# A change to a kernel

A Trainium2 kernel in Tile. Each change is traced through the code before it is run; then its result is given, and at the end why.

## The inputs

From the reference program:

~~~python
kernel_name = 'mk_perceiver_d1_seqx_r4_7f30c4'
~~~

The reference program's inputs, by name, type and shape:

~~~text
x: float32 [16, 64, 256]
ctx_1024: float32 [16, 1024, 256]
L0_xattn_cos: float32 [1024, 32]
L0_xattn_sin: float32 [1024, 32]
L0_xattn_ln_lat_g: float32 [256]
L0_xattn_ln_lat_b: float32 [256]
L0_xattn_ln_ctx_g: float32 [256]
L0_xattn_ln_ctx_b: float32 [256]
L0_xattn_Wq: float32 [256, 1024]
L0_xattn_Wkv: float32 [256, 2048]
L0_xattn_Wo: float32 [1024, 256]
L0_xattn_bo: float32 [256]
L0_attn_Wqkv: float32 [768, 256]
L0_attn_bqkv: float32 [768]
L0_attn_Wout: float32 [256, 256]
L0_attn_bout: float32 [256]
L0_attn_proj: float32 [16, 16, 64]
L0_ffn_Wg: float32 [256, 8]
L0_ffn_W1: float32 [8, 256, 1024]
L0_ffn_b1: float32 [8, 1024]
L0_ffn_W2: float32 [8, 1024, 256]
L0_ffn_b2: float32 [8, 256]
~~~

## The kernel

This version passes the check below. Parts that the changes do not touch are left out, as marked.

~~~python
from contextlib import ExitStack
import concourse.bass as bass
import concourse.tile as tile
from concourse import mybir
from concourse.bass import ds
from concourse.masks import make_identity
F32 = mybir.dt.float32
F32R = mybir.dt.float32r
F16 = mybir.dt.float16
AF = mybir.ActivationFunctionType
U32 = mybir.dt.uint32
I32 = mybir.dt.int32
ALU = mybir.AluOpType
AX = mybir.AxisListType
P = 128
D = 256
S = 1024
NT = 64
H = 16
DFF = 1024
NE = 8
PAY = 258
WS = 64.0
EMAX = 59874.14171519782
EMIN = 1.670170079024566e-05
class Ker:
    def __init__(self, ctx, tc, a, nb):
        self.tc, self.nc, self.a, self.nb = tc, tc.nc, a, nb
        self.ng = nb // 2
        self.cp = ctx.enter_context(tc.tile_pool(name="cp", bufs=1))
        self.dr = ctx.enter_context(tc.tile_pool(name="dr", bufs=2, space=bass.MemoryType.DRAM))
        self.pp = ctx.enter_context(tc.tile_pool(name="pp", bufs=2, space=bass.MemoryType.PSUM))
        nc = self.nc
        self.ident = self.cp.tile([P, P], F32, name="ident")
        make_identity(nc, self.ident)
        self.mhalf = self.cp.tile([P, 8], F32, name="mhalf")
        nc.gpsimd.memset(self.mhalf, -0.5)
        self.ones1 = self.cp.tile([1, P], F32, name="ones1")
        nc.gpsimd.memset(self.ones1, 1.0)
        self.x = {}
    def split(self, hi, lo, src, scale=1.0):
        nc = self.nc
        h = hi.bitcast(F32) if hi.dtype == F32R else hi
        nc.scalar.activation(hi, src, AF.Copy, scale=scale)
        if scale == 1.0:
            nc.vector.tensor_tensor(lo, src, h, ALU.subtract)
        else:
            nc.vector.scalar_tensor_tensor(lo, src, scale, h, ALU.mult, ALU.subtract)
    def rsig(self, pool, mv, n, tag):
        nc = self.nc
        v = pool.tile([P, n], F32, name=f"rv{tag}", tag=f"rv{tag}")
        nc.vector.tensor_scalar(v, mv[:, :, 1], 1e-5, None, ALU.add)
        r = pool.tile([P, n], F32, name=f"rr{tag}", tag=f"rr{tag}")
        nc.gpsimd.tensor_tensor(r, v, self.mhalf[:, :n], ALU.pow)
        nb = pool.tile([P, n], F32, name=f"rn{tag}", tag=f"rn{tag}")
        nc.vector.scalar_tensor_tensor(nb, mv[:, :, 0], -1.0, r, ALU.mult, ALU.mult)
        return r, nb
    def lnorm(self, pool, x, tag):
        nc = self.nc
        st = pool.tile([P, 6], F32, name=f"st{tag}", tag=f"st{tag}")
        nc.vector.bn_stats(st, x)
        mv = pool.tile([P, 1, 2], F32, name=f"mv{tag}", tag=f"mv{tag}")
        nc.vector.bn_aggr(mv[:, 0], st)
        r, nb = self.rsig(pool, mv, 1, tag)
        y = pool.tile([P, D], F32, name=f"y{tag}", tag=f"y{tag}")
        nc.vector.tensor_scalar(y, x, r, nb, ALU.mult, ALU.add)
        return y
    def transpose256(self, y):
        t = self.pp.tile([P, 2, P], F32, name="tr", tag="m")
        for kt in range(2):
            self.nc.tensor.transpose(t[:, kt], y[:, kt * P:(kt + 1) * P], self.ident)
        return t
    def weights(self, wp):
        nc, a, tc = self.nc, self.a, self.tc
        self.ct = wp.tile([P, S], F32, name="ct")
        self.sn = wp.tile([P, S], F32, name="sn")
        self.wkh = wp.tile([P, 2, 1024], F16, name="wkh")
        self.wkl = wp.tile([P, 2, 1024], F16, name="wkl")
        self.wvh = wp.tile([P, 2, 1024], F16, name="wvh")
        self.wvl = wp.tile([P, 2, 1024], F16, name="wvl")
        self.woh = wp.tile([P, 8, D], F16, name="woh")
        self.wol = wp.tile([P, 8, D], F16, name="wol")
        self.wq = wp.tile([P, 2, 1024], F32, name="wq")
        self.wqkv = wp.tile([P, 2, 768], F32, name="wqkv")
        self.wout = wp.tile([P, 2, D], F32, name="wout")
        self.proj = wp.tile([P, 2, 4, P], F32, name="proj")
        self.cols = wp.tile([P, 16], F32, name="cols")
        self.bo = wp.tile([P, D], F32, name="bo")
        self.bv = wp.tile([P, D], F32, name="bv")
# ... lines 90 to 133 stand in the diff
        self.x[g] = x
        nc.sync.dma_start(x, self.a["x"][g * P:(g + 1) * P, :])
        y = self.lnorm(sp, x, "a")
        y = self.lnorm(sp, y, "a")
        nc.gpsimd.tensor_tensor(x, x, self.bo, ALU.add)
        t = self.transpose256(y)
        latT = sp.tile([P, 2, P], F32, name="latT", tag="tT", bufs=2)
        for kt in range(2):
            nc.vector.tensor_scalar(latT[:, kt], t[:, kt], self.cols[:, 4 + kt:5 + kt],
                                    self.cols[:, 6 + kt:7 + kt], ALU.mult, ALU.add)
        yield
        for hf in range(2):
            ps = pp.tile([P, 4, P], F32, name="qps", tag="m")
            for i in range(4):
                for kt in range(2):
                    nc.tensor.matmul(ps[:, i], self.wq[:, kt, (hf * 4 + i) * P:(hf * 4 + i + 1) * P],
                                     latT[:, kt], start=(kt == 0), stop=(kt == 1))
            for b2 in range(2):
                qt = sp.tile([P, 4, 2, NT], F32, name="qbd", tag="qbd", bufs=5)
                nc.vector.tensor_tensor(
                    qt,
                    ps[:, :, b2 * NT:(b2 + 1) * NT].unsqueeze(2).broadcast_to([P, 4, 2, NT]),
                    self.hmask.unsqueeze(1).unsqueeze(3).broadcast_to([P, 4, 2, NT]),
                    ALU.mult)
                self.q[(2 * g + b2, hf)] = qt
            yield
    def zprep(self, b):
        nc, sp, pp, a = self.nc, self.sp, self.pp, self.a
        src = a["ctx"][b].rearrange("(p t) d -> p t d", t=8)
        for j in range(4):
            if j % 2 == 0:
                zth = sp.tile([P, 2, 512], F16, name="zth", tag="zth", bufs=3)
                ztl = sp.tile([P, 2, 512], F16, name="ztl", tag="ztl", bufs=3)
                self.zt[(b, j // 2)] = (zth, ztl)
            c = sp.tile([P, 2, D], F32, name="c", tag="c", bufs=4)
            nc.sync.dma_start(c, src[:, 2 * j:2 * j + 2, :])
            st = sp.tile([P, 2, 6], F32, name="cst", tag="cst")
            mv = sp.tile([P, 2, 2], F32, name="cmv", tag="cmv")
            for i in range(2):
                nc.vector.bn_stats(st[:, i], c[:, i])
                nc.vector.bn_aggr(mv[:, i], st[:, i])
            r, nb = self.rsig(sp, mv, 2, "c")
            for i in range(2):
                nc.gpsimd.tensor_scalar(c[:, i], c[:, i], r[:, i:i + 1], nb[:, i:i + 1],
                                        ALU.mult, ALU.add)
            nc.gpsimd.memset(c[:, :, 0:1], 1.0)
            yield
            t = pp.tile([P, 2, 2, P], F32, name="ztp", tag="m")
            for kt in range(2):
                for i in range(2):
                    nc.tensor.transpose(t[:, kt, i], c[:, i, kt * P:(kt + 1) * P], self.ident)
            dst = slice(j % 2 * 2 * P, (j % 2 * 2 + 2) * P)
            tf = t.rearrange("p k i s -> p k (i s)")
            nc.scalar.activation(zth[:, :, dst], tf, AF.Copy)
            nc.vector.tensor_tensor(ztl[:, :, dst], tf, zth[:, :, dst], ALU.subtract)
            self.c[(b, j)] = c
            yield
    def zsplit(self, b):
        nc, sp = self.nc, self.sp
        for j in range(4):
            c = self.c.pop((b, j))
            zh = sp.tile([P, 2, D], F32R, name="zh", tag="zh", bufs=5)
            zl = sp.tile([P, 2, D], F32R, name="zl", tag="zl", bufs=5)
            nc.scalar.activation(zh, c, AF.Copy)
            nc.gpsimd.tensor_tensor(zl, c, zh.bitcast(F32), ALU.subtract)
            self.z[(b, j)] = (zh, zl)
            yield
    def akeys(self, u):
        nc, sp, pp = self.nc, self.sp, self.pp
        b, hf = divmod(u, 2)
        for sc in range(2):
            zth, ztl = self.zt[(b, sc)]
            cs = slice(sc * 512, (sc + 1) * 512)
            for mp in range(2):
                k1 = sp.tile([P, 2, 512], F32, name="k1", tag="k1", bufs=6)
                qq = sp.tile([P, 2, 512], F32, name="qq", tag="qq", bufs=2)
                self.k[(u, sc, mp)] = k1
                for mi in range(2):
                    m = hf * 4 + mp * 2 + mi
                    ms = slice(m * P, (m + 1) * P)
                    ps = pp.tile([P, 512], F32, name="kps", tag="k")
                    n = 0
                    for w, zs in ((self.wkh, (zth, ztl)), (self.wkl, (zth,))):
                        for kt in range(2):
                            for z in zs:
                                nc.tensor.matmul(ps, w[:, kt, ms], z[:, kt],
                                                 start=(n == 0), stop=(n == 5))
                                n += 1
                    nc.vector.tensor_tensor(k1[:, mi], ps, self.ct[:, cs], ALU.mult)
                    nc.vector.tensor_tensor(qq[:, mi], ps, self.sn[:, cs], ALU.mult)
                    if mi == 1:
                        nc.gpsimd.dma_start(k1[0:64], qq[64:128], accum_op=ALU.add)
                        nc.gpsimd.dma_start(k1[64:128], qq[0:64], accum_op=ALU.add)
                    yield
    def bscore(self, u, st):
        nc, sp, pp = self.nc, self.sp, self.pp
        b, hf = divmod(u, 2)
        q = self.q[(b, hf)]
        ps = pp.tile([P, 512], F32, name="sps", tag="s")
        for i in range(4):
            k1 = self.k[(u, st // 4, i // 2)]
            nc.tensor.matmul(ps[:, i * P:(i + 1) * P], k1[:, i % 2, (st % 4) * P:(st % 4 + 1) * P],
# ... lines 236 to 243 left out
    def cacc(self, u, st):
        nc, sp, pp = self.nc, self.sp, self.pp
# ... lines 246 to 256 left out
    def epi(self, u):
        nc, sp, pp = self.nc, self.sp, self.pp
        b, hf = divmod(u, 2)
        g, b2 = divmod(b, 2)
# ... lines 261 to 271 left out
        oh = sp.tile([P, 2, 512], F16, name="oh", tag="oh", bufs=1)
        ol = sp.tile([P, 2, 512], F16, name="ol", tag="ol", bufs=1)
        self.split(oh, ol, of)
        yield
        ps = pp.tile([P, 4, NT], F32, name="vps", tag="m")
        for i in range(4):
            n = 0
            for w, os_ in ((self.wvh, (oh, ol)), (self.wvl, (oh,))):
                for kt in range(2):
                    for o in os_:
                        for h2 in range(2):
                            hl = 2 * i + h2
                            hc = (hf * 8 + hl) * 64
                            nc.tensor.matmul(ps[h2 * 64:(h2 + 1) * 64, i], w[:, kt, hc:hc + 64],
                                             o[:, kt, hl * NT:(hl + 1) * NT],
                                             start=(n == 0), stop=(n == 5))
                        n += 1
        if (b2, hf) == (0, 0):
            self.ath = sp.tile([P, 8, P], F16, name="ath", tag="ath")
            self.atl = sp.tile([P, 8, P], F16, name="atl", tag="atl")
        dst = (slice(None), slice(hf * 4, hf * 4 + 4), slice(b2 * NT, (b2 + 1) * NT))
        self.split(self.ath[dst], self.atl[dst], ps, 1.0 / WS)
        yield
        if (b2, hf) == (1, 1):
            ps = pp.tile([P, D], F32, name="wops", tag="m")
            n = 0
            for i in range(8):
                for at, w in ((self.ath, self.woh), (self.ath, self.wol), (self.atl, self.woh)):
# ... lines 300 to 302 left out
            nc.vector.scalar_tensor_tensor(x, ps, 1.0 / WS, x, ALU.mult, ALU.add)
            yield
            self.lo.append(self.linattn(g))
    def linattn(self, g):
        nc, sp, pp = self.nc, self.sp, self.pp
        x = self.x[g]
        y = self.lnorm(sp, x, "a")
        nc.gpsimd.tensor_tensor(x, x, self.bout, ALU.add)
# ... lines 311 to 313 left out
        yield
        ps = pp.tile([P, 4, P], F32, name="qkps", tag="m")
        for m in range(4):
            for kt in range(2):
                nc.tensor.matmul(ps[:, m], self.wqkv[:, kt, m * P:(m + 1) * P], yT[:, kt],
                                 start=(kt == 0), stop=(kt == 1))
        qk = sp.tile([P, 4, P], F32, name="qk", tag="qk", bufs=1)
        for m in range(4):
            nc.vector.tensor_scalar(qk[:, m], ps[:, m], self.cols[:, 8 + m:9 + m], None, ALU.add)
        ps = pp.tile([P, D], F32, name="vvps", tag="m")
        for kt in range(2):
            nc.tensor.matmul(ps, yT[:, kt], self.wqkv[:, kt, 512:768], start=(kt == 0), stop=(kt == 1))
        va = sp.tile([P, H, 17], F32, name="va", tag="va", bufs=1)
        nc.vector.tensor_tensor(va[:, :, 0:16], ps.rearrange("p (h d) -> p h d", d=16),
                                self.bv.rearrange("p (h d) -> p h d", d=16), ALU.add)
        nc.gpsimd.memset(va[:, :, 16:17], 1.0)
        yield
        cps = pp.tile([P, H, 17], F32, name="cps", tag="m")
        for hg in range(2):
            f = []
            for w in range(2):
                ps = pp.tile([P, 4, P], F32, name="fps", tag="m")
                for i in range(4):
                    nc.tensor.matmul(ps[:, i], self.proj[:, hg, i], qk[:, 2 * w + hg], start=True, stop=True)
                ft = sp.tile([P, 4, P], F32, name="ft", tag="ft", bufs=2)
                nc.scalar.activation(ft, ps, AF.Relu)
                f.append(ft)
            yield
            for hq in range(2):
                ps = pp.tile([P, 4, P], F32, name="atps", tag="m")
                for i in range(4):
                    pr, r0 = i, hq * 64
                    nc.tensor.matmul(ps[:, i], f[1][r0:r0 + 64, pr], f[0][r0:r0 + 64, pr],
                                     start=True, stop=True)
                am = sp.tile([P, 4, P], F32, name="am", tag="am", bufs=1)
                nc.vector.tensor_tensor(am, ps, self.cmask.unsqueeze(1).broadcast_to([P, 4, P]), ALU.mult)
# ... lines 350 to 352 left out
                yield
        nr = sp.tile([P, H, 1], F32, name="nr", tag="nr", bufs=1)
        nc.vector.tensor_scalar(nr, cps[:, :, 16:17], 1e-6, None, ALU.add)
        nc.vector.reciprocal(nr, nr)
        co = sp.tile([P, H, 16], F32, name="co", tag="co", bufs=1)
        nc.vector.tensor_tensor(co, cps[:, :, 0:16], nr.broadcast_to([P, H, 16]), ALU.mult)
        t = self.transpose256(co.rearrange("p h d -> p (h d)"))
        cT = sp.tile([P, 2, P], F32, name="cT", tag="tT", bufs=2)
        nc.scalar.copy(cT, t)
        yield
        ps = pp.tile([P, D], F32, name="lops", tag="m")
        for kt in range(2):
            nc.tensor.matmul(ps, cT[:, kt], self.wout[:, kt], start=(kt == 0), stop=(kt == 1))
        nc.vector.tensor_tensor(x, ps, x, ALU.add)
        yield
        yield from self.gate(g)
    def attention(self):
        tc = self.tc
        nu = 2 * self.nb
        self.c, self.q, self.z, self.zt, self.k, self.p = {}, {}, {}, {}, {}, {}
        with tc.tile_pool(name="wp", bufs=1) as wp:
# ... lines 374 to 387 stand in the diff
                def step(q):
                    while q:
                        try:
                            next(q[0])
                            return True
                        except StopIteration:
                            q.pop(0)
                    return False
                for u in range(nu + 1):
                    b, hf = divmod(u, 2)
                    ak = self.akeys(u + 1) if u + 1 < nu else iter(())
                    zp = iter(())
                    if b + 1 < self.nb:
                        zp = self.zsplit(b + 1) if hf else self.zprep(b + 1)
                    if u % 4 == 1 and u // 4 + 1 < self.ng:
                        qp = self.qprep(u // 4 + 1)
                    for st in range(8):
                        if u < nu:
                            self.bscore(u, st)
                        next(zp, None)
                        next(ak, None)
                        cu, cst = divmod(u * 8 + st - LAG, 8)
                        if 0 <= cu < nu:
# ... lines 411 to 417 stand in the diff
                        if not step(hi) or st % 2:
                            step(self.lo)
                for _ in ws:
                    pass
                while step(hi) or step(self.lo):
                    pass
                self.table(sp)
# ... lines 425 to 460 stand in the diff
        pay = sp.tile([P, 2, PAY], F32, name="pay", tag="pay", bufs=1)
        y = self.lnorm(sp, x, "a")
        for j in range(2):
            nc.gpsimd.tensor_copy(pay[:, j, :D], y)
            nc.gpsimd.tensor_scalar(pay[:, j, D + 1:D + 2], self.tid, 1.0, float(g * P), ALU.mult, ALU.add)
        t = self.transpose256(y)
        yT = sp.tile([P, 2, P], F32, name="yT", tag="tT", bufs=2)
        nc.scalar.copy(yT, t)
        yield
        ps = pp.tile([P, NE], F32, name="gps", tag="m")
        for kt in range(2):
            nc.tensor.matmul(ps, yT[:, kt], self.wg[:, kt], start=(kt == 0), stop=(kt == 1))
        lg = sp.tile([P, NE], F32, name="lg", tag="lg")
        nc.vector.tensor_copy(lg, ps)
        m8 = sp.tile([P, 8], F32, name="m8", tag="m8")
        nc.vector.max(m8, lg)
        ix = sp.tile([P, 8], U32, name="ix", tag="ix")
        nc.vector.max_index(ix, m8, lg)
        df = sp.tile([P, 1], F32, name="df", tag="df")
        nc.vector.tensor_tensor(df, m8[:, 1:2], m8[:, 0:1], ALU.subtract)
# ... lines 481 to 483 left out
        nc.vector.tensor_scalar(w[:, 0:1], e, 1.0, None, ALU.add)
        nc.vector.reciprocal(w[:, 0:1], w[:, 0:1])
        nc.vector.tensor_tensor(w[:, 1:2], e, w[:, 0:1], ALU.mult)
        nc.vector.tensor_scalar(pay[:, :, D], w, 1.0 / WS, None, ALU.mult)
# ... lines 488 to 490 left out
        for j in range(2):
            nc.vector.tensor_scalar(m[:, j], self.io[:, 0], ixf[:, j:j + 1], None, ALU.is_equal)
        mm = sp.tile([P, NE], F32, name="mm", tag="mm")
        nc.vector.tensor_tensor(mm, m[:, 0], m[:, 1], ALU.add)
        yield
        ps = pp.tile([P, NE], F32, name="rps", tag="m")
        nc.tensor.matmul(ps, self.tri, mm, start=True, stop=False)
        nc.tensor.matmul(ps, self.ones, self.msum, start=False, stop=True)
        rk = sp.tile([P, 1, NE], F32, name="rk", tag="rk")
        nc.vector.tensor_tensor(rk[:, 0], ps, self.io[:, 1], ALU.add)
        rr = sp.tile([P, 2, NE], F32, name="rr_", tag="rr_")
        nc.vector.tensor_tensor(rr, m, rk.broadcast_to([P, 2, NE]), ALU.mult)
        sf = sp.tile([P, 2], F32, name="sf", tag="sf")
        nc.vector.tensor_reduce(sf, rr, AX.X, ALU.add)
        si = [sp.tile([P, 1], U32, name=f"si{j}", tag=f"si{j}") for j in range(2)]
        for j in range(2):
            nc.vector.tensor_copy(si[j], sf[:, j:j + 1])
        nc.vector.tensor_tensor(self.msum, self.msum, mm, ALU.add)
        for j in range(2):
            nc.gpsimd.indirect_dma_start(self.buf, bass.IndirectOffsetOnAxis(ap=si[j], axis=0),
                                         pay[:, j], None)
        gw = sp.tile([P, NE], F32, name="gw", tag="gw")
        nc.vector.tensor_scalar(gw, m[:, 0], w[:, 0:1], None, ALU.mult)
        nc.vector.scalar_tensor_tensor(gw, m[:, 1], w[:, 1:2], gw, ALU.mult, ALU.add)
        yield
        t = pp.tile([P, P], F32, name="gtr", tag="m")
        nc.tensor.transpose(t[:NE], gw, self.ident)
        gT = sp.tile([NE, P], F32, name="gT", tag="gT")
        nc.vector.tensor_copy(gT, t[:NE])
        ps = pp.tile([P, D], F32, name="b2ps", tag="m")
        nc.tensor.matmul(ps, gT, self.b2, start=True, stop=True)
        nc.vector.tensor_tensor(x, ps, x, ALU.add)
        nc.sync.dma_start(self.a["out"][g * P:(g + 1) * P, :], x)
# ... lines 524 to 529 stand in the diff
                if q < 4:
                    kt, c = divmod(q, 2)
                    src = a["w1"][e, kt * P:(kt + 1) * P, c * 512:(c + 1) * 512]
                    dst = wf
                else:
                    f = 2 * (q - 4)
                    src = a["w2"][e, f * P:(f + 2) * P, :].rearrange("(f p) d -> p f d", p=P)
                    dst = wf.rearrange("p (f d) -> p f d", f=2)
                nc.sync.dma_start(dst, src)
                wo = sp.tile([P, 2, 512], F16, name="wo2", tag="wo2", bufs=2)
                self.split(wo[:, 0], wo[:, 1], wf, WS)
                nc.sync.dma_start(self.wd[e, :, q * 1024:(q + 1) * 1024],
# ... lines 542 to 548 stand in the diff
        nc.vector.tensor_copy(c[:, :, 0], ps[0:1])
        k = self.tc_
        b = sp.tile([1, NE, NE], F32, name="tb", tag="tb", bufs=1)
        nc.vector.tensor_tensor(b, c.broadcast_to([1, NE, NE]),
                                k[:, 0:64].rearrange("p (e r) -> p e r", e=NE), ALU.is_gt)
        t = sp.tile([1, 1, NE], F32, name="tt", tag="tt", bufs=1)
        nc.vector.tensor_reduce(t[:, 0], b, AX.X, ALU.add)
        nc.vector.tensor_tensor(b, t.broadcast_to([1, NE, NE]),
# ... lines 557 to 632 stand in the diff
        k = Ker(ctx, tc, a, nb)
        k.moe_setup()
        k.attention()
        k.moe()
def _layout(**i):
    import numpy as np
    f = lambda n: np.ascontiguousarray(np.asarray(i[n], dtype=np.float32))
    x, ctx = f("x"), f("ctx_1024")
    nb = x.shape[0]
    r = {}
    r["x"] = x.reshape(nb * NT, D)
    r["ctx"] = ctx
    for n in ("cos", "sin"):
        t = f("L0_xattn_" + n)
        t = t.reshape(P, 8, 32).transpose(2, 1, 0).reshape(32, S)
        r[n] = np.tile(t, (4, 1))
    perm = np.array([(2 * m + h2) * 64 + hf * 32 + j
                     for m in range(8) for hf in range(2) for h2 in range(2) for j in range(32)])
    wkv = f("L0_xattn_Wkv")
    r["wk"] = wkv[:, :1024][:, perm]
    r["wv"] = wkv[:, 1024:]
    r["wq"] = f("L0_xattn_Wq")[:, perm]
    r["wo"] = f("L0_xattn_Wo")
    r["bo"] = f("L0_xattn_bo")
    r["wqkv"] = f("L0_attn_Wqkv").T
    r["wout"] = f("L0_attn_Wout").T
    bq = f("L0_attn_bqkv")
    r["bv"] = bq[512:]
    r["bout"] = f("L0_attn_bout")
    pr = f("L0_attn_proj")
    pj = np.zeros((P, 2, 4, P), np.float32)
    for h in range(H):
        hl = h % 8
        pj[hl * 16:(hl + 1) * 16, h // 8, hl // 2, (hl % 2) * 64:(hl % 2 + 1) * 64] = pr[h]
    r["proj"] = pj
    col = lambda v: v.reshape(-1, P).T
    cg = f("L0_xattn_ln_ctx_g")
    r["gc0"] = cg[0:1]
    r["cols"] = np.concatenate(
        [col(cg), col(f("L0_xattn_ln_ctx_b")), col(f("L0_xattn_ln_lat_g")),
         col(f("L0_xattn_ln_lat_b")), col(bq[:512]), np.zeros((P, 4), np.float32)], axis=1)
    hm = np.zeros((P, 2), np.float32)
    for p in range(P):
        hm[p, (p // 32) % 2] = 0.125
# ... lines 677 to 689 stand in the diff
    r["w2"] = f("L0_ffn_W2")
    r["b1"] = f("L0_ffn_b1").reshape(NE, 8, P).transpose(0, 2, 1)
    r["b2"] = f("L0_ffn_b2")
    return {k: np.ascontiguousarray(v) for k, v in r.items()}
def kernel(**inputs):
    import numpy as np
    import concourse.bacc as bacc
    from concourse.bass_utils import run_bass_kernel_spmd as run
    nb = inputs["x"].shape[0]
    nc = bacc.Bacc("TRN2", target_bir_lowering=False, num_devices=1)
    arrays, args = {}, {}
    for name, v in _layout(**inputs).items():
        arrays[f"in_{name}_dram"] = v
        args[name] = nc.dram_tensor(f"in_{name}_dram", v.shape, mybir.dt.from_np(v.dtype),
                                    kind="ExternalInput").ap()
    args["out"] = nc.dram_tensor("out_0_dram", (nb * NT + P, D), F32, kind="ExternalOutput").ap()
# ... lines 706 to 708 left out
    return np.asarray(r.results[0]["out_0_dram"])[:nb * NT].reshape(nb, NT, D)
~~~

## The check

Each version is built for the chip and then run in the instruction-level simulator with its race detector on. The run must end, and the outputs must be finite and agree with the reference within bounds. A version can fail by a data race, a semaphore race, a deadlock, NaN or inf, wrong values, a read of memory that it has not written, or a refusal by the build. The simulator fills memory that was never written with NaN and refuses most reads of bytes that still belong to an earlier tile. Tile gives a tile its slot at its first write; tiles of one tag take their slots in the order in which the code first writes them, while other ready work may be reordered; a deadlock over slots is found when the kernel is built.

## Change 1, to the kernel above

~~~diff
--- before.py
+++ after.py
@@ -90,44 +90,61 @@
         self.bout = wp.tile([P, D], F32, name="bout")
         self.hmask = wp.tile([P, 2], F32, name="hmask")
         self.cmask = wp.tile([P, P], F32, name="cmask")
-        with tc.tile_pool(name="wtmp", bufs=2) as tp:
-            nc.scalar.dma_start(self.cols, a["cols"])
-            nc.sync.dma_start(self.hmask, a["hmask"])
-            for ap, row in ((self.bo, "bo"), (self.bv, "bv"), (self.bout, "bout")):
-                nc.scalar.dma_start(ap, a[row].partition_broadcast(P))
-            nc.sync.dma_start(self.ct, a["cos"])
-            nc.sync.dma_start(self.sn, a["sin"])
-            nc.vector.tensor_scalar(self.ct, self.ct, 1.0 / WS, None, ALU.mult)
-            nc.vector.tensor_scalar(self.sn[0:64], self.sn[0:64], 1.0 / WS, None, ALU.mult)
-            nc.vector.tensor_scalar(self.sn[64:128], self.sn[64:128], -1.0 / WS, None, ALU.mult)
-            nc.sync.dma_start(self.wq, a["wq"].rearrange("(k p) n -> p k n", p=P))
-            g0 = tp.tile([P, 1], F32, name="g0", tag="g0")
-            nc.scalar.dma_start(g0, a["gc0"].partition_broadcast(P))
-            for src, hi, lo in (("wk", self.wkh, self.wkl), ("wv", self.wvh, self.wvl)):
-                w = tp.tile([P, 2, 1024], F32, name="w", tag="w")
-                nc.sync.dma_start(w, a[src].rearrange("(k p) n -> p k n", p=P))
-                r0 = tp.tile([P, 1024], F32, name="r0", tag="r0")
-                nc.scalar.dma_start(r0, a[src][0:1, :].squeeze(0).partition_broadcast(P))
-                nc.vector.tensor_scalar(r0, r0, g0, None, ALU.mult)
-                w2 = tp.tile([P, 2, 1024], F32, name="w2", tag="w2")
-                for kt in range(2):
-                    nc.vector.scalar_tensor_tensor(
-                        w2[:, kt], w[:, kt], self.cols[:, kt:kt + 1], r0, ALU.mult, ALU.subtract)
-                for half in range(2):
-                    ps = self.pp.tile([P, 512], F32, name="bw", tag="m")
-                    for kt in range(2):
-                        nc.tensor.matmul(ps[0:1], self.cols[:, 2 + kt:3 + kt],
-                                         w[:, kt, half * 512:(half + 1) * 512],
-                                         start=(kt == 0), stop=(kt == 1))
-                    nc.vector.tensor_copy(w2[0:1, 0, half * 512:(half + 1) * 512], ps[0:1])
-                self.split(hi, lo, w2, WS)
-            w = tp.tile([P, 8, D], F32, name="wo_", tag="w")
-            nc.sync.dma_start(w, a["wo"].rearrange("(k p) n -> p k n", p=P))
-            self.split(self.woh, self.wol, w, WS)
-            nc.sync.dma_start(self.wqkv, a["wqkv"].rearrange("(k p) n -> p k n", p=P))
-            nc.sync.dma_start(self.wout, a["wout"].rearrange("(k p) n -> p k n", p=P))
-            nc.sync.dma_start(self.proj, a["proj"])
-            nc.sync.dma_start(self.cmask, a["cmask"])
+        nc.scalar.dma_start(self.cols, a["cols"])
+        self.g0 = wp.tile([P, 1], F32, name="g0")
+        nc.scalar.dma_start(self.g0, a["gc0"].partition_broadcast(P))
+    def kv_weights(self, src, hi, lo, c):
+        nc, sp, a = self.nc, self.sp, self.a
+        cs = slice(c * 512, (c + 1) * 512)
+        w = sp.tile([P, 2, 512], F32, name="w", tag="k1", bufs=6)
+        nc.sync.dma_start(w, a[src][:, cs].rearrange("(k p) n -> p k n", p=P))
+        r0 = sp.tile([P, 512], F32, name="r0", tag="p", bufs=2)
+        nc.scalar.dma_start(r0, a[src][0:1, cs].squeeze(0).partition_broadcast(P))
+        nc.vector.tensor_scalar(r0, r0, self.g0, None, ALU.mult)
+        w2 = sp.tile([P, 2, 512], F32, name="w2", tag="qq", bufs=2)
+        for kt in range(2):
+            nc.vector.scalar_tensor_tensor(
+                w2[:, kt], w[:, kt], self.cols[:, kt:kt + 1], r0, ALU.mult, ALU.subtract)
+        ps = self.pp.tile([P, 512], F32, name="bw", tag="m")
+        for kt in range(2):
+            nc.tensor.matmul(ps[0:1], self.cols[:, 2 + kt:3 + kt], w[:, kt],
+                             start=(kt == 0), stop=(kt == 1))
+        nc.vector.tensor_copy(w2[0:1, 0], ps[0:1])
+        self.split(hi[:, :, cs], lo[:, :, cs], w2, WS)
+    def tables(self):
+        nc, a = self.nc, self.a
+        nc.scalar.dma_start(self.ct, a["cos"])
+        nc.scalar.dma_start(self.sn, a["sin"])
+        nc.vector.tensor_scalar(self.ct, self.ct, 1.0 / WS, None, ALU.mult)
+        nc.vector.tensor_scalar(self.sn[0:64], self.sn[0:64], 1.0 / WS, None, ALU.mult)
+        nc.vector.tensor_scalar(self.sn[64:128], self.sn[64:128], -1.0 / WS, None, ALU.mult)
+    def q_weights(self):
+        nc, a = self.nc, self.a
+        nc.scalar.dma_start(self.hmask, a["hmask"])
+        nc.scalar.dma_start(self.bo, a["bo"].partition_broadcast(P))
+        for hf in range(2):
+            nc.scalar.dma_start(self.wq[:, :, hf * 512:(hf + 1) * 512],
+                                a["wq"][:, hf * 512:(hf + 1) * 512].rearrange("(k p) n -> p k n", p=P))
+    def late_weights(self):
+        nc, sp, a = self.nc, self.sp, self.a
+        for c in range(2):
+            self.kv_weights("wv", self.wvh, self.wvl, c)
+            yield
+        for c in range(2):
+            w = sp.tile([P, 4, D], F32, name="wo_", tag="k1", bufs=6)
+            cs = slice(c * 4, c * 4 + 4)
+            nc.sync.dma_start(w, a["wo"][c * 512:(c + 1) * 512].rearrange("(k p) n -> p k n", p=P))
+            self.split(self.woh[:, cs], self.wol[:, cs], w, WS)
+            yield
+        for ap, row in ((self.bv, "bv"), (self.bout, "bout")):
+            nc.sync.dma_start(ap, a[row].partition_broadcast(P))
+        nc.sync.dma_start(self.wqkv, a["wqkv"].rearrange("(k p) n -> p k n", p=P))
+        nc.sync.dma_start(self.wout, a["wout"].rearrange("(k p) n -> p k n", p=P))
+        yield
+        nc.sync.dma_start(self.proj, a["proj"])
+        nc.sync.dma_start(self.cmask, a["cmask"])
+        self.moe_consts()
+        yield
     def qprep(self, g):
         nc, sp, pp = self.nc, self.sp, self.pp
         x = sp.tile([P, D], F32, name="x", tag="x", bufs=3)
@@ -374,14 +391,25 @@
             self.weights(wp)
             with tc.tile_pool(name="sp", bufs=2) as sp:
                 self.sp = sp
-                for _ in self.zprep(0):
-                    pass
-                for _ in self.zsplit(0):
+                self.kv_weights("wk", self.wkh, self.wkl, 0)
+                zp = self.zprep(0)
+                for _ in range(4):
+                    next(zp)
+                self.tables()
+                ak = self.akeys(0)
+                for _ in range(2):
+                    next(ak)
+                self.q_weights()
+                for _ in zp:
                     pass
                 for _ in self.qprep(0):
                     pass
-                for _ in self.akeys(0):
+                for _ in ak:
                     pass
+                self.kv_weights("wk", self.wkh, self.wkl, 1)
+                for _ in self.zsplit(0):
+                    pass
+                lw, bi = self.late_weights(), self.bufinit()
                 hi, self.lo, qp = [], [], iter(())
                 ws = self.wsplit()
                 LAG = 2
@@ -411,7 +439,9 @@
                             self.cacc(cu, cst)
                             if cst == 7:
                                 hi.append(self.epi(cu))
-                        if st % 4 == 2:
+                        if u == 0:
+                            next(lw, None)
+                        elif next(bi, 0) == next(bi, 0) == 0 and st % 3 == 1:
                             next(ws, None)
                         if st % 2 == 1:
                             next(qp, None)
@@ -425,36 +455,40 @@
     def moe_setup(self):
         nc, a, cp = self.nc, self.a, self.cp
         n = self.ng * P
-        self.R = n
-        self.ntile = 2 * self.ng + NE - 1
+        self.R = max(n, 2 * P)
+        self.nx = max(2 * self.ng - 4, 8)
         dr1 = self.dr
         self.buf = dr1.tile([NE * self.R + P, PAY], F32, name="buf", bufs=1)
-        self.wd = dr1.tile([NE, P, 8192], F16, name="wd", bufs=1)
+        self.wd = dr1.tile([NE, P, 8192 + 16], F16, name="wd", bufs=1)
         self.wg = cp.tile([P, 2, NE], F32, name="wg")
-        nc.scalar.dma_start(self.wg, a["wg"].rearrange("(k p) n -> p k n", p=P))
         self.b2 = cp.tile([NE, D], F32, name="b2")
-        nc.scalar.dma_start(self.b2, a["b2"])
         self.io = cp.tile([P, 2, NE], F32, name="io")
-        nc.scalar.dma_start(self.io, a["iota"].partition_broadcast(P))
         self.tri = cp.tile([P, P], F32, name="tri")
-        nc.scalar.dma_start(self.tri, a["tri"])
         self.ones = cp.tile([P, P], F32, name="ones")
+        self.tid = cp.tile([P, 1], F32, name="tid")
+        self.msum = cp.tile([P, NE], F32, name="msum")
+        self.tc_ = cp.tile([1, 128 + NE * (self.nx + 1)], F32, name="tc_")
         nc.gpsimd.memset(self.ones, 1.0)
-        self.tid = cp.tile([P, 1], F32, name="tid")
-        nc.scalar.dma_start(self.tid, a["tid"])
-        self.msum = cp.tile([P, NE], F32, name="msum")
         nc.gpsimd.memset(self.msum, 0.0)
-        self.tc_ = cp.tile([1, 128 + NE * self.ntile], F32, name="tc_")
-        nc.scalar.dma_start(self.tc_, a["tabc"])
-        with self.tc.tile_pool(name="zp", bufs=1) as zp:
-            z = zp.tile([P, 4, PAY], F32, name="zrow")
-            nc.gpsimd.memset(z, 0.0)
-            nc.gpsimd.tensor_scalar(z[:, :, D + 1:D + 2], z[:, :, D + 1:D + 2], self.tid, float(n),
-                                    ALU.add, ALU.add)
-            for r in range(0, NE * self.R, 4 * P):
-                nc.sync.dma_start(self.buf[r:r + 4 * P].rearrange("(t p) d -> p t d", p=P), z)
-            nc.sync.dma_start(self.buf[NE * self.R:], z[:, 0])
-            nc.sync.dma_start(a["out"][n:n + P, :], z[:, 0, :D])
+    def moe_consts(self):
+        nc, a = self.nc, self.a
+        nc.sync.dma_start(self.wg, a["wg"].rearrange("(k p) n -> p k n", p=P))
+        nc.sync.dma_start(self.b2, a["b2"])
+        nc.sync.dma_start(self.io, a["iota"].partition_broadcast(P))
+        nc.sync.dma_start(self.tri, a["tri"])
+        nc.sync.dma_start(self.tc_, a["tabc"])
+    def bufinit(self):
+        nc, a, n = self.nc, self.a, self.ng * P
+        nc.sync.dma_start(self.tid, a["tid"])
+        z = self.sp.tile([P, 2, PAY], F32, name="zrow", tag="pay", bufs=1)
+        nc.gpsimd.memset(z, 0.0)
+        nc.gpsimd.tensor_scalar(z[:, :, D + 1:D + 2], self.tid.unsqueeze(1).broadcast_to([P, 2, 1]),
+                                1.0, float(n), ALU.mult, ALU.add)
+        nc.sync.dma_start(a["out"][n:n + P, :], z[:, 0, :D])
+        for r in range(0, NE * self.R + P, 2 * P):
+            m = min(2, (NE * self.R + P - r) // P)
+            nc.sync.dma_start(self.buf[r:r + m * P].rearrange("(t p) d -> p t d", p=P), z[:, :m])
+            yield
     def gate(self, g):
         nc, sp, pp = self.nc, self.sp, self.pp
         x = self.x.pop(g)
@@ -524,6 +558,9 @@
         yield
     def wsplit(self):
         nc, sp, a = self.nc, self.sp, self.a
+        b1 = sp.tile([P, NE, 8], F32, name="b1s", tag="b1s", bufs=1)
+        nc.sync.dma_start(b1, a["b1"].rearrange("e p f -> p e f"))
+        nc.sync.dma_start(self.wd[:, :, 8192:].rearrange("e p f -> p e f"), b1.bitcast(F16))
         for e in range(NE):
             for q in range(8):
                 wf = sp.tile([P, 512], F32, name="wf", tag="wf", bufs=2)
@@ -542,7 +579,8 @@
                                   wo.rearrange("p h n -> p (h n)"))
                 yield
     def table(self, sp):
-        nc, pp, NTL = self.nc, self.pp, self.ntile
+        nc, pp, nx = self.nc, self.pp, self.nx
+        n1 = nx + 1
         ps = pp.tile([P, NE], F32, name="nps", tag="m")
         nc.tensor.matmul(ps, self.ones, self.msum, start=True, stop=True)
         c = sp.tile([1, NE, 1], F32, name="tcn", tag="tcn", bufs=1)
@@ -557,76 +595,97 @@
                                 k[:, 64:128].rearrange("p (e r) -> p e r", e=NE), ALU.mult)
         ce = sp.tile([1, 1, NE], F32, name="ce", tag="ce", bufs=1)
         nc.vector.tensor_reduce(ce[:, 0], b, AX.X, ALU.add)
-        d = sp.tile([1, NTL, NE], F32, name="td", tag="td", bufs=1)
+        d = sp.tile([1, n1, NE], F32, name="td", tag="td", bufs=1)
         ki = k[:, 128:].rearrange("p (i e) -> p i e", e=NE)
-        nc.vector.tensor_tensor(d, ce.broadcast_to([1, NTL, NE]), ki, ALU.is_le)
-        ei = sp.tile([1, NTL], F32, name="ei", tag="ei", bufs=1)
+        nc.vector.tensor_tensor(d, ce.broadcast_to([1, n1, NE]), ki, ALU.is_le)
+        ei = sp.tile([1, n1], F32, name="ei", tag="ei", bufs=1)
         nc.vector.tensor_reduce(ei, d, AX.X, ALU.add)
-        nc.vector.tensor_tensor(d, d, t.broadcast_to([1, NTL, NE]), ALU.mult)
-        st = sp.tile([1, NTL], F32, name="st_", tag="st_", bufs=1)
+        nc.vector.tensor_tensor(d, d, t.broadcast_to([1, n1, NE]), ALU.mult)
+        st = sp.tile([1, n1], F32, name="st_", tag="st_", bufs=1)
         nc.vector.tensor_reduce(st, d, AX.X, ALU.add)
-        ri = sp.tile([1, NTL], F32, name="ri", tag="ri", bufs=1)
+        ri = sp.tile([1, n1], F32, name="ri", tag="ri", bufs=1)
         nc.vector.tensor_tensor(ri, ki[:, :, 0], st, ALU.subtract)
-        nc.vector.tensor_scalar(ri, ri, float(P), None, ALU.mult)
+        nc.vector.tensor_scalar(ri, ri, float(P), float(2 * P), ALU.mult, ALU.add)
         nc.vector.scalar_tensor_tensor(ri, ei, float(self.R), ri, ALU.mult, ALU.add)
         nc.vector.tensor_scalar(ri, ri, float(NE * self.R), None, ALU.min)
+        self.tab = self.cp.tile([1, 2, n1], I32, name="tab")
+        nc.vector.tensor_copy(ri[:, nx:], ce[:, 0, NE - 1:])
         nc.vector.tensor_scalar(ei, ei, float(NE - 1), None, ALU.min)
-        self.tab = self.cp.tile([1, 2, NTL], I32, name="tab")
         nc.vector.tensor_copy(self.tab[:, 0], ei)
         nc.vector.tensor_copy(self.tab[:, 1], ri)
+    def expert_load(self, e, row, nt):
+        nc, mp = self.nc, self.mp
+        wt = mp.tile([P, 8 * 1024 + 16], F16, name="wt", tag="wt", bufs=4)
+        nc.sync.dma_start(wt, self.wd[ds(e, 1)].rearrange("o p n -> (o p) n"))
+        xg = mp.tile([P, nt, PAY], F32, name="xg", tag="xg", bufs=4)
+        nc.scalar.dma_start(xg, self.buf[ds(row, nt * P), :].rearrange("(t p) d -> p t d", p=P))
+        return wt, xg
+    def expert(self, wt, xg, nt):
+        nc, pp, mp, a = self.nc, self.pp, self.mp, self.a
+        N = nt * P
+        b1 = wt[:, 8192:].bitcast(F32)
+        wt = wt[:, :8192].rearrange("p (q h n) -> p q h n", q=8, h=2)
+        ti = mp.tile([P, nt, 1], U32, name="ti", tag="ti", bufs=4)
+        nc.vector.tensor_copy(ti, xg[:, :, D + 1:D + 2])
+        t = pp.tile([P, 2, nt, P], F32, name="xtr", tag="m")
+        for kt in range(2):
+            for i in range(nt):
+                nc.tensor.transpose(t[:, kt, i], xg[:, i, kt * P:(kt + 1) * P], self.ident)
+        xh = mp.tile([P, 2, N], F16, name="xh", tag="xh", bufs=3)
+        xl = mp.tile([P, 2, N], F16, name="xl", tag="xl", bufs=3)
+        self.split(xh, xl, t.rearrange("p k i n -> p k (i n)"))
+        nf = 4 // nt
+        hh = mp.tile([P, 8, N], F16, name="hh", tag="hh", bufs=2)
+        hl = mp.tile([P, 8, N], F16, name="hl", tag="hl", bufs=2)
+        for c in range(8 // nf):
+            ps = pp.tile([P, nf, N], F32, name="hps", tag="k")
+            for fi in range(nf):
+                f = c * nf + fi
+                n = 0
+                for h, xs in ((0, (xh, xl)), (1, (xh,))):
+                    for kt in range(2):
+                        for xx in xs:
+                            nc.tensor.matmul(
+                                ps[:, fi], wt[:, kt * 2 + f // 4, h, f % 4 * P:(f % 4 + 1) * P],
+                                xx[:, kt], start=(n == 0), stop=(n == 5))
+                            n += 1
+            hf = mp.tile([P, nf, N], F32, name="hf", tag="hf", bufs=3)
+            for fi in range(nf):
+                f = c * nf + fi
+                nc.scalar.activation(hf[:, fi], ps[:, fi], AF.Relu, bias=b1[:, f:f + 1], scale=1.0 / WS)
+            fs = slice(c * nf, (c + 1) * nf)
+            self.split(hh[:, fs], hl[:, fs], hf)
+        for i in range(nt):
+            ts_ = slice(i * P, (i + 1) * P)
+            ps = pp.tile([P, D], F32, name="eps", tag="s")
+            n = 0
+            for f in range(8):
+                fs = slice(f % 2 * D, (f % 2 + 1) * D)
+                for ht, h in ((hh, 0), (hh, 1), (hl, 0)):
+                    nc.tensor.matmul(ps, ht[:, f, ts_], wt[:, 4 + f // 2, h, fs],
+                                     start=(n == 0), stop=(n == 23))
+                    n += 1
+            y = mp.tile([P, D], F32, name="y", tag="y", bufs=4)
+            nc.vector.tensor_scalar(y, ps, xg[:, i, D:D + 1], None, ALU.mult)
+            nc.gpsimd.indirect_dma_start(a["out"], bass.IndirectOffsetOnAxis(ap=ti[:, i], axis=0),
+                                         y, None, compute_op=ALU.add)
     def moe(self):
-        nc, tc, a, pp = self.nc, self.tc, self.a, self.pp
+        nc, tc = self.nc, self.tc
+        n1 = min(6, self.nx)
+        def regs(i):
+            return (nc.sync.value_load(self.tab[0:1, 0, i:i + 1], min_val=0, max_val=NE - 1),
+                    nc.scalar.value_load(self.tab[0:1, 1, i:i + 1], min_val=0, max_val=NE * self.R))
         with tc.tile_pool(name="mp", bufs=2) as mp:
-            for i in range(self.ntile):
-                ev = nc.sync.value_load(self.tab[0:1, 0, i:i + 1], min_val=0, max_val=NE - 1)
-                rv = nc.sync.value_load(self.tab[0:1, 1, i:i + 1], min_val=0, max_val=NE * self.R)
-                xg = mp.tile([P, PAY], F32, name="xg", tag="xg", bufs=4)
-                nc.sync.dma_start(xg, self.buf[ds(rv, P), :])
-                b1 = mp.tile([P, 8], F32, name="b1", tag="b1", bufs=4)
-                nc.sync.dma_start(b1, a["b1"][ds(ev, 1)].rearrange("o p f -> (o p) f"))
-                wt = mp.tile([P, 8, 2, 512], F16, name="wt", tag="wt", bufs=4)
-                wsrc = self.wd[ds(ev, 1)].rearrange("o p (q h n) -> (o p) q h n", q=8, h=2)
-                for hf in range(2):
-                    nc.sync.dma_start(wt[:, hf * 4:hf * 4 + 4], wsrc[:, hf * 4:hf * 4 + 4])
-                ti = mp.tile([P, 1], U32, name="ti", tag="ti", bufs=4)
-                nc.vector.tensor_copy(ti, xg[:, D + 1:D + 2])
-                t = self.transpose256(xg[:, :D])
-                xh = mp.tile([P, 2, P], F16, name="xh", tag="xh")
-                xl = mp.tile([P, 2, P], F16, name="xl", tag="xl")
-                self.split(xh, xl, t)
-                hh, hl = [], []
-                for c in range(2):
-                    ps = pp.tile([P, 4, P], F32, name="hps", tag="k")
-                    for f in range(4):
-                        n = 0
-                        for h, xs in ((0, (xh, xl)), (1, (xh,))):
-                            for kt in range(2):
-                                for xx in xs:
-                                    nc.tensor.matmul(ps[:, f], wt[:, kt * 2 + c, h, f * P:(f + 1) * P],
-                                                     xx[:, kt], start=(n == 0), stop=(n == 5))
-                                    n += 1
-                    hf = mp.tile([P, 4, P], F32, name="hf", tag="hf")
-                    for f in range(4):
-                        nc.scalar.activation(hf[:, f], ps[:, f], AF.Relu,
-                                             bias=b1[:, c * 4 + f:c * 4 + f + 1], scale=1.0 / WS)
-                    h_ = mp.tile([P, 4, P], F16, name="hh", tag="hh", bufs=4)
-                    l_ = mp.tile([P, 4, P], F16, name="hl", tag="hl", bufs=4)
-                    self.split(h_, l_, hf)
-                    hh.append(h_)
-                    hl.append(l_)
-                ps = pp.tile([P, D], F32, name="eps", tag="s")
-                n = 0
-                for f in range(8):
-                    w = wt[:, 4 + f // 2]
-                    fs = slice(f % 2 * D, (f % 2 + 1) * D)
-                    for ht, h in ((hh, 0), (hh, 1), (hl, 0)):
-                        nc.tensor.matmul(ps, ht[f // 4][:, f % 4], w[:, h, fs],
-                                         start=(n == 0), stop=(n == 23))
-                        n += 1
-                y = mp.tile([P, D], F32, name="y", tag="y", bufs=3)
-                nc.vector.tensor_scalar(y, ps, xg[:, D:D + 1], None, ALU.mult)
-                nc.gpsimd.indirect_dma_start(a["out"], bass.IndirectOffsetOnAxis(ap=ti, axis=0),
-                                             y, None, compute_op=ALU.add)
+            self.mp = mp
+            for e in range(NE):
+                self.expert(*self.expert_load(e, e * self.R, 2), 2)
+            for i in range(n1):
+                self.expert(*self.expert_load(*regs(i), 1), 1)
+            if self.nx > n1:
+                m = nc.values_load(self.tab[0:1, 1, self.nx:self.nx + 1], min_val=0, max_val=self.nx)
+                with tc.If(m > n1):
+                    for i in range(n1, self.nx):
+                        self.expert(*self.expert_load(*regs(i), 1), 1)
 def perceiver_kernel(tc, a):
     nb = a["ctx"].shape[0]
     with ExitStack() as ctx:
@@ -677,13 +736,15 @@
     r["hmask"] = hm
     s, t = np.meshgrid(np.arange(P), np.arange(P), indexing="ij")
     r["cmask"] = ((s <= t) & (s // NT == t // NT)).astype(np.float32)
-    n, ntile = nb * NT, nb + NE - 1
+    n = nb * NT
+    nx = max(nb - 4, 8)
     e8 = np.arange(NE)
-    r["iota"] = np.stack([e8, e8 * n]).astype(np.float32)
+    r["iota"] = np.stack([e8, e8 * max(n, 2 * P)]).astype(np.float32)
     r["tri"] = (s < t).astype(np.float32)
     r["tid"] = np.arange(P, dtype=np.float32)[:, None]
     r["tabc"] = np.concatenate(
-        [np.tile(e8 * P, NE), (e8[None, :] <= e8[:, None]).ravel(), np.repeat(np.arange(ntile), NE)]
+        [np.tile((e8 + 2) * P, NE), (e8[None, :] <= e8[:, None]).ravel(),
+         np.repeat(np.arange(nx + 1), NE)]
     ).astype(np.float32)[None, :]
     r["wg"] = f("L0_ffn_Wg")
     r["w1"] = f("L0_ffn_W1")
~~~

### Trace

1. The hunks in order.
- weights: pool `wtmp` goes. `kv_weights` (per 512-column half, tags k1, p, qq, PSUM m), `tables`, `q_weights` and `late_weights` replace it.
- attention prologue: wk half 0, four steps of `zprep(0)`, tables, two steps of `akeys(0)`, q weights, the rest of zprep, qprep, the rest of akeys, wk half 1, zsplit.
- loop: `lw` is stepped at u == 0; `bi` twice per step after that; `ws` once `bi` is spent and st % 3 == 1.
- moe_setup: R, nx, `wd` wider by 16 halves; constants move to `moe_consts`; `bufinit` uses tag pay, bufs=1.
- wsplit: b1 is copied into `wd[:, :, 8192:]`.
- table: n1 = nx+1 entries, row offset 2P, tile count in the last slot.
- moe: 8 static two-tile experts, 6 dynamic ones, the rest under `tc.If`.
- layout: iota and tabc follow.

2. Prologue reads. Four `next(zp)` finish j=0 and j=1, so both halves of `zt[(0,0)]` are written. Two `next(ak)` run sc=0, mp=0, m=0,1: columns 0..255 of wkh/wkl, written by c=0. `akeys(0)` has hf=0, m=0..3, columns 0..511 only. sc=1 comes after zprep ends. `akeys(1)` reads columns 512..1023 in the loop, after `kv_weights(..., 1)`. `ct` and `sn` are written before `ak` starts, and `hmask`, `bo`, `wq` before qprep. No read comes early.

3. k1 slots, 6. Order of first writes: w(wk0), k(0,0,0), k(0,0,1), k(0,1,0), k(0,1,1), w(wk1). w(wk0) frees at once, so four stay live. In u=0, `bscore` comes first, then `ak`, then `lw`:
- st0: k(1,0,0) is the fifth, w(wv0) the sixth, freed after its last reader.
- st1: w(wv1) reuses that slot.
- st2: k(1,0,1) is the sixth. `wo_` c=0 is a seventh: live are k(0,0,0), k(0,0,1), k(0,1,0), k(0,1,1), k(1,0,0), k(1,0,1).

It needs k(0,0,*) released, whose last reader is `bscore(0,3)` (`st // 4 == 0`), traced later.

4. Is step 3 a cycle? `wo_` is first written by `nc.sync.dma_start`. `bscore(0,3)` reads k(0,0,*) and q and writes a PSUM s tile; its printed part needs nothing from `wo_`. The split of `wo_` puts a Copy on ScalarE and a subtract on VectorE, but only ready work is scheduled and other work may go first. The p tile of `bscore(0,3)` follows r0(wv1) in tag order, and what that r0 and its reader need, w(wv1), a qq slot and a p slot, is all earlier. After `bscore(0,3)` two slots free. They go to `wo_` c0 and `wo_` c1, and both release after their splits. k(1,1,0) at st4 then finds a slot. No cycle arises from k1.

5. Tag p with `bufs=2` and LAG=2. The p allocation in `bscore` is in the left-out lines 236–243. r0(wv0) comes between p0 and p1 and finds a free slot. r0(wv1) comes after p1, so it waits until an earlier tile of the tag is released. The readers of p0 are in the left-out lines as well. The printed lines show no dependence of it on wv, so the wait appears to resolve. Whether the bufs value matches the passing code's cannot be seen.

6. Late weights against readers. `lw` has six yields and ends at st5 of u=0. `epi(0)` is queued when cu=0, cst=7, that is u*8+st=9 (u=1, st=1). wv, wo, wqkv, proj, cmask and the MoE constants are all written before then.

7. `bufinit` against `gate(0)`. Passing tabc and shapes give n = nb*64, and the printed inputs give nb = 16. Trips number ceil((8R+128)/256). For nb=16, R=1024 gives 33 trips. Two go per step from u=1, so it ends near u=3, st=0. The expression `next(bi,0) == next(bi,0) == 0` evaluates both calls: None == None, then None == 0 is false. `epi(3)` is queued at u=4, st=1, and the gate scatter comes later still. From u=1 to u=4 there are 24 steps, 48 trips, enough for R ≤ 1520, that is nb ≤ 22. For nb=32 there are 65 trips, ending near u=5, st=1. The gate runs after four epi steps and about ten linattn steps, with the scatter at about u=5 or 6; the pay slot then forces a wait in either case. `tid` is loaded at u=1, before its first use.

8. `ws` is drained by `for _ in ws` at the end, so all of `wd` is written, b1 columns included. The b1 copy is SBUF [P,8,16] f16 to a DRAM view `p e f` with 32-byte runs, same dtype, no cast. In `expert`, `wt[:, 8192:]` starts at byte 16384, which is 4-aligned, and yields [P,8] f32. The b1 halves are raw f32 bits viewed as f16. Low halves with all-ones exponent read as f16 NaN or inf while in `wd` and `wt`: about 1 in 32 of 8192 values, so certain to occur. They are only moved by DMA, and read by compute only through the F32 bitcast. The Trainium skill does not say whether the simulator checks a DMA's payload for finiteness.

9. Table. t[e] counts r with count > (r+2)*128, up to 8 extra tiles. Rows are e*R + 256 + (i−start)*128, clamped to NE*R. Unused i give ei=8, so the row clamps to the dummy block at NE*R, rows NE*R..NE*R+127, inside `buf`. The static load at e=7 reads 7R..7R+255, within range since R ≥ 256. A count of at most R keeps extra tiles inside the expert's region. Dummy rows carry weight 0 and token id n+p, unique within one scatter, and `out[n:n+P]` is zeroed. The tabc length 128+8(nx+1) matches `tc_` when 2*ng = nb. Extra tiles total at most 2n/128 − 4 = nb − 4 when two experts take everything, so nx covers the worst case.

10. PSUM shapes. xtr with nt=2 is 2·2·128·4 = 2048 B, one bank. hps is nf·N = 512 floats. Each `ps[:, fi]` group finishes before the next start, so no two groups are open together. Indices `kt*2 + f//4` and `f%4` match the wsplit layout.

11. SBUF in mp, per partition: wt 4×16416 = 65664, xg 4×2064, xh and xl 6 KiB, hh and hl 16 KiB, hf 6 KiB, y 4 KiB. That is near 104 KiB, with wp and sp closed.

12. The accumulating scatters to `out` follow each other on one DRAM tensor, which Tile tracks. `rv` is loaded on scalar and used by a scalar DMA, `ev` on sync for a sync DMA. The `If` reuses tags whose earlier tiles release before it.

13. Weighing. No printed line gives a certain fault. The slot waits in steps 3–5 resolve by reordering but rest partly on hidden lines. The NaN-patterned f16 payload of step 8 is the riskiest new access; the line `b1 = wt[:, 8192:].bitcast(F32)` closes it for compute. The `If` with `values_load` is a lesser build risk. The forecast is a pass, with moderate confidence.

Verdict before the run: it passes the check (chance of passing: 52 in 100).

### Result

The version produced NaN or inf.

~~~text
NonfiniteError: b1s_1656 has 273 nan elements, 1.666259765625%
~~~

## Trying a fix

Step 8 found this payload. `b1s_1656` is tile `b1s`, read as `b1.bitcast(F16)` by the DMA into `wd`; 273 of its 128·8·16 = 16384 halves are NaN, the printed 1.666%. The `wd` to `wt` load would move them too, so as long as it is read as F16, `wd` needs genuine f16 values.

~~~diff
--- before.py
+++ after.py
@@ -561,5 +561,8 @@
         b1 = sp.tile([P, NE, 8], F32, name="b1s", tag="b1s", bufs=1)
         nc.sync.dma_start(b1, a["b1"].rearrange("e p f -> p e f"))
-        nc.sync.dma_start(self.wd[:, :, 8192:].rearrange("e p f -> p e f"), b1.bitcast(F16))
+        bs = sp.tile([P, NE, 2, 8], F16, name="bs", tag="wo2", bufs=2)
+        self.split(bs[:, :, 0], bs[:, :, 1], b1)
+        nc.sync.dma_start(self.wd[:, :, 8192:].rearrange("e p f -> p e f"),
+                          bs.rearrange("p e h f -> p e (h f)"))
         for e in range(NE):
             for q in range(8):
@@ -624,5 +627,6 @@
         nc, pp, mp, a = self.nc, self.pp, self.mp, self.a
         N = nt * P
-        b1 = wt[:, 8192:].bitcast(F32)
+        b1 = mp.tile([P, 8], F32, name="b1", tag="b1", bufs=4)
+        nc.vector.tensor_tensor(b1, wt[:, 8192:8200], wt[:, 8200:8208], ALU.add)
         wt = wt[:, :8192].rearrange("p (q h n) -> p q h n", q=8, h=2)
         ti = mp.tile([P, nt, 1], U32, name="ti", tag="ti", bufs=4)
~~~

The 16 spare columns now hold eight high and eight low f16 parts per expert, finite for ordinary biases, and `expert` adds them in fp32. The rounding left is tiny. `bs` takes 256 bytes of an existing 2048-byte `wo2` slot, and `b1` adds 128 bytes over four slots in `mp`. The MoE phase behind the fault, above all the `tc.If`, has not run yet and is the remaining risk. Chance of passing: 76 in 100.

The patched version passed the check.

The run confirms that the check passes with finite bias halves; it was not on a chip. The patch removes what the check refused: no access by `wsplit` or `expert` now reads raw fp32 bias bits as fp16. It only quiets the check, since by the printed code the refused version copied the bias bits unchanged and computed with them as fp32. It gives up the bit-exact fp32 bias and adds a split and one VectorE addition per `expert` call. A bias beyond fp16 range would overflow. Whether the branch `m > n1` was taken is not shown.

## Why change 1 failed

A DMA's source operand is tested for NaN in the dtype of its access, even when the DMA only copies it; the rule comes from the message. Before the change, `b1` went from `a["b1"]` into an F32 tile, so no fp16 view existed.

By the code, both sides of the failing DMA were F16, no cast occurred, and compute read the bias as F32. Likely only the checker objects; a chip was not run.

The trace in hindsight. Step 8 called the bit patterns "certain to occur" but left open whether a DMA's payload is checked. Step 13 then closed it: "the line `b1 = wt[:, 8192:].bitcast(F32)` closes it for compute". That assumed that only compute reads are tested, and the line does nothing for the earlier DMA in `wsplit`. The stated check lists "NaN or inf" among the failures, apart from its demand that the outputs be finite. A certain NaN pattern in an operand should therefore have outranked a pass.

Step 13's "No printed line gives a certain fault" was false as well, since the line `b1.bitcast(F16)` in `wsplit` gives the operand that the check refused. The trace named no second fault, and the patched version showed none.

To carry over. When a change packs fp32 data into an fp16 buffer by `bitcast`, check every access under the narrow view, DMA sources included, for bit patterns that read as NaN. A later bitcast back to fp32 does not protect the earlier copy from the simulator's finiteness check.
